# A change to a kernel

A Trainium2 kernel in raw Bass. Each change is traced through the code before it is run; then its result is given, and at the end why.

## The inputs

From the reference program:

~~~python
kernel_name = 'mk_cond_seq_d4_seqx_r8_7a886b'
~~~

The reference program's inputs, by name, type and shape:

~~~text
x: float32 [16, 128, 128]
itok_B_0_15: int32 [16]
itok_B_34_63: int32 [16]
fside_Bx16xSxS_0: float32 [16, 16, 128, 128]
itok_B_0_7: int32 [16]
itok_B_6_14: int32 [16]
mask_Bx1xSxS_bk0: bool [16, 1, 128, 128]
L0_cond_down_W: float32 [32, 128]
L0_cond_down_b: float32 [32]
L0_cond_up_W: float32 [128, 32]
L0_cond_up_b: float32 [128]
L0_cond_expert_W: float32 [16, 32, 32]
L0_cond_expert_b: float32 [16, 32]
L0_cond_domain_emb: float32 [16, 32]
L0_cond_ln_gamma: float32 [128]
L0_cond_ln_beta: float32 [128]
L1_cond_W_ada: float32 [128, 256]
L1_cond_b_ada: float32 [256]
L1_cond_Wq: float32 [128, 128]
L1_cond_bq: float32 [128]
L1_cond_Wk: float32 [128, 128]
L1_cond_bk: float32 [128]
L1_cond_Wv: float32 [128, 128]
L1_cond_bv: float32 [128]
L1_cond_Wo: float32 [128, 128]
L1_cond_bo: float32 [128]
L1_cond_W1: float32 [128, 512]
L1_cond_b1: float32 [512]
L1_cond_W2: float32 [512, 128]
L1_cond_b2: float32 [128]
L1_cond_g2: float32 [128]
L1_cond_beta2: float32 [128]
L2_cond_Wi: float32 [8, 128, 512]
L2_cond_bi: float32 [8, 512]
L2_cond_Wo: float32 [8, 512, 128]
L2_cond_bo: float32 [8, 128]
L2_cond_gamma: float32 [8, 128]
L2_cond_beta: float32 [8, 128]
L3_cond_ln_g: float32 [128]
L3_cond_ln_b: float32 [128]
L3_cond_subj_emb: float32 [32, 64]
L3_cond_hyp_w1: float32 [64, 128]
L3_cond_hyp_b1: float32 [128]
L3_cond_hyp_w2: float32 [128, 128]
L3_cond_hyp_b2: float32 [128]
L3_cond_sty_w1: float32 [128, 64]
L3_cond_sty_b1: float32 [64]
L3_cond_sty_w2: float32 [64, 256]
L3_cond_sty_b2: float32 [256]
L3_cond_router_w: float32 [128, 8]
L3_cond_exp_w1: float32 [8, 128, 512]
L3_cond_exp_b1: float32 [8, 512]
L3_cond_exp_w2: float32 [8, 512, 128]
L3_cond_exp_b2: float32 [8, 128]
~~~

## The kernel

This version passes the check below. Parts that the changes do not touch are left out, as marked.

~~~python
from contextlib import ExitStack
import numpy as np
import concourse.bass as bass
from concourse import mybir
F32, BF16, F32R = mybir.dt.float32, mybir.dt.bfloat16, mybir.dt.float32r
I32, U32, U8 = mybir.dt.int32, mybir.dt.uint32, mybir.dt.uint8
ALU = mybir.AluOpType
ACT = mybir.ActivationFunctionType
AX = mybir.AxisListType.X
B, S, D = 16, 128, 128
GB = 4
NG, GT = B // GB, GB * S
A0, E0 = 32, 16
H, DH = 16, 8
HQ = 4
NQ = H // HQ
FF, FC = 512, 4
E2, E3 = 8, 8
SUB, SE = 32, 64
N_CONST, N_EARLY, N_WEIGHT = 200, 1632, 1832
CW = 32
C_VECTORS = 14
MASKED = -1.0e30
Q_PIECES = (0, 0, 1, 1, 0, 2)
K_PIECES = (0, 1, 0, 1, 2, 0)
TWO_PI_PARTS = (6.28125, 0.0019340515136718750, 1.2556659146e-06)
ROUNDER = 12582912.0
SETUP_ID2 = 11
SETUP_ONEHOT = 14
SETUP_ANGLE = 22
SETUP_WSEL = 24
SETUP_ADA = 31
def wait_apart(eng, sem, value, met, met_value):
    value = value if isinstance(value, int) else eng.to_reg(value)
    eng.wait_ge(met, met_value)
    eng.wait_ge(sem, value)
def after_start(eng, sem, value):
    if not (isinstance(value, int) and value <= 0):
        eng.wait_ge(sem, value)
class Chain:
    def __init__(self, eng, sem, base=0):
        self.eng, self.sem, self.base, self.n = eng, sem, base, 0
    def did(self, ins):
        ins.then_inc(self.sem, 1)
        self.n += 1
    def join(self):
        self.eng.wait_ge(self.sem, self.base + self.n)
    def join_apart(self, met, met_value):
        wait_apart(self.eng, self.sem, self.base + self.n, met, met_value)
    def step(self, ins):
        self.did(ins)
        self.join()
def program(nc, t, out):
    ctx = ExitStack()
    with ctx:
        build(nc, ctx, t, out)
def build(nc, ctx, dram, out):
    def sb(name, shape, dt=F32):
        return ctx.enter_context(nc.sbuf_tensor(name, shape, dt))
    def sem(name):
        return ctx.enter_context(nc.semaphore(name))
# ... lines 62 to 123 left out
    with nc.sbuf_tensor("w1e", [128, 4096], F32) as w1e, \
            nc.sbuf_tensor("v_rows", [S, B, D], F32) as v_rows, \
            nc.sbuf_tensor("y_rows", [S, B, D], F32) as y_rows, \
            nc.sbuf_tensor("query_stack", [128, 2 * H * GT], BF16) as query_stack, \
            nc.sbuf_tensor("key_stack", [128, 2 * H * GT], BF16) as key_stack:
# ... lines 129 to 148 left out
    ps = ctx.enter_context(nc.psum_tensor("ps", [128, 8, 512], F32))
    scr = nc.dram_tensor("qk_pieces", [2, 3, 128, B * S], BF16).ap()
    def bank4(n):
        return ps[:, n, :].rearrange("p (a b) -> p a b", a=4)
    IOTA, FREQ, PHASE, TURN = (cst[:, i:i + 1] for i in range(4))
# ... lines 154 to 156 left out
    def flat(x):
        return x.rearrange("p b d -> p (b d)")
    def col(i, n=128):
        return cols[0:n, i:i + 1]
# ... lines 161 to 186 left out
    att_v, l0_v, ffn_v, side_v = sem("att_v"), sem("l0_v"), sem("ffn_v"), sem("side_v")
# ... lines 188 to 190 left out
    experts_loaded, xs_staged = sem("experts_loaded"), sem("xs_staged")
    xs_ready, xs_psum, hf_ready = sem("xs_ready"), sem("xs_psum"), sem("hf_ready")
    w1_psum, ff_ready, w2_psum, x3_ready, x2b_ready = (sem("w1_psum"), sem("ff_ready"), sem("w2_psum"),
                                                       sem("x3_ready"), sem("x2b_ready"))
# ... lines 195 to 203 left out
    FIRST, EARLY, WEIGHTS = 16 * 4, 16, 16 * 2
    @block.sync
    def _(sp):
        x_dram = dram["x"].rearrange("b s d -> s b d")
        def load_bias(b, j):
            sp.dma_start(biasx[:, j, :, :], dram["attn_bias"][b]).then_inc(bias_loaded[j], 16)
        def load_x(g):
            sp.dma_start(x_in[:, g * GB:(g + 1) * GB, :], x_dram[:, g * GB:(g + 1) * GB, :]).then_inc(x_loaded[g], 16)
# ... lines 212 to 224 left out
        def store_pieces(g, which):
            sp.wait_ge(piece3[which], g + 1)
            sp.dma_start(scr[which, :, :, g * GT:(g + 1) * GT].rearrange("p d t -> d p t"),
                         pieces[which][:, :, :]).then_inc(pieces_out[which], 16)
        def load_stack(g, par):
            for which, st_, pcs in ((0, qst, Q_PIECES), (1, kst, K_PIECES)):
                for c, p in enumerate(pcs):
                    sp.dma_start(st_[DH * c:DH * c + DH, par, :, :],
                                 scr[which, p, :, bass.ts(g, GT)].rearrange("(h r) t -> r h t", r=DH)
                                 ).then_inc(stack_in, 16)
# ... lines 235 to 244 left out
        def load_group(g):
            if not (isinstance(g, int) and g == 1):
                sp.wait_ge(scores_ready, (g - 1) * GB * NQ)
            sp.wait_ge(stack_in, g * 12 * 16)
            load_stack(g, g % 2)
            for j in range(GB):
                sp.wait_ge(xt_ready, ((g - 1) * GB + j + 1) * NQ)
                load_bias(g * GB + j, j)
# ... lines 253 to 259 left out
        def load_l2(b, j):
            e = sp.value_load(id2[0:1, bass.ds(b, 1)], min_val=0, max_val=E2 - 1)
            sp.dma_start(w2slot[j], dram["l2_w"][e]).then_inc(w2_loaded[j], 16)
        def load_rows2(b, j):
            e = sp.value_load(id2[0:1, bass.ds(b, 1)], min_val=0, max_val=E2 - 1)
            sp.dma_start(rows2[:, j, :, :], dram["l2_rows"][e].partition_broadcast(128)).then_inc(rows2_loaded, 16)
# ... lines 266 to 270 left out
        def refill(g):
            for j in range(GB):
                wait_apart(sp, wo2_psum, (g - 1) * GB + j + 1, setup_v, SETUP_ID2)
                load_l2(g * GB + j, j)
            wait_apart(sp, x4_ready, g, setup_v, SETUP_ID2)
            for j in range(GB):
                load_rows2(g * GB + j, j)
        out_rows = out.rearrange("b s d -> s b d")
        def store(g):
            sp.wait_ge(m_acc, (g + 1) * E3 * GB)
            sp.dma_start(out_rows[:, bass.ts(g, GB), :], x4[:, bass.ts(g, GB), :]).then_inc(stored, 16)
# ... lines 282 to 289 left out
    def _(pe):
        def mm(o, l, r, start=True, stop=True, **kw):
            return pe.matmul(o, l, r, start=start, stop=stop, **kw)
        def turn_x(g):
            pe.wait_ge(x_loaded[g], 16)
            if g >= 2:
                pe.wait_ge(xT_ready, g - 1)
            for j in range(GB):
                ins = pe.transpose(bank4(g % 2)[:, j, :], x_in[:, g * GB + j, :], ident[:, :])
            ins.then_inc(xT_psum, 1)
# ... lines 300 to 305 left out
        ins.then_inc(setup_pe, 1)
        mm(ps[0:A0, 5, 0:B], sel_small[0:E0, 64:96], oh[0:E0, 0, :], stop=False)
        mm(ps[0:A0, 5, 0:B], sel_small[0:E0, 96:128], oh[0:E0, 1, :], start=False).then_inc(setup_pe, 1)
        turn_x(2)
        turn_x(3)
# ... lines 311 to 315 left out
        def adapt(g):
            pe.wait_ge(gelu_ready, g + 1)
            if g >= 2:
                pe.wait_ge(eT_ready, g - 1)
            for j in range(GB):
                b = g * GB + j
                ins = mm(ps[0:A0, 4 + g % 2, j * S:(j + 1) * S], wsel[:, b, :], hT[:, b * S:(b + 1) * S])
            ins.then_inc(exp_psum, 1)
        def up(g):
            pe.wait_ge(eT_ready, g + 1)
            if g >= 2:
                pe.wait_ge(up_read, g - 1)
            for j in range(GB):
                b = g * GB + j
                ins = mm(bank4(6 + g % 2)[:, j, :], eT[:, b * S:(b + 1) * S], w_up[:, :])
            ins.then_inc(up_psum, 1)
# ... lines 332 to 361 left out
        def turn_x1(g):
            pe.wait_ge(xn1_ready, g + 1)
            if g >= 2:
                pe.wait_ge(yT_ready, g - 1)
            for j in range(GB):
                ins = pe.transpose(bank4(g % 2)[:, j, :], xn1[:, g * GB + j, :], ident[:, :])
            ins.then_inc(yT_psum, 1)
        turn_x1(0)
        for g in range(NG):
# ... lines 371 to 382 left out
            for j in range(GB):
                bank = 4 + 2 * (g % 2) + j // 2
                here = ps[:, bank, (j % 2) * 256:(j % 2) * 256 + 256]
                mm(here, yT[g % 2][:, j, :], w_vi[:, :], stop=False)
                ins = mm(here, ones[:, :], rows[0:1, 2:4, :].rearrange("p a d -> p (a d)"), start=False)
            ins.then_inc(vy_psum, 1)
        def scores(tn, gn, jn, q):
            if q == 0 and jn == 0:
                pe.wait_ge(stack_in, (gn + 1) * 12 * 16)
            if not (isinstance(tn, int) and 4 * tn + q < 2):
                pe.wait_ge(scores_read, NQ * tn + q - 1)
            par = gn % 2
            for i in range(HQ):
                h = q * HQ + i
                ins = mm(bank4(q % 2)[:, i, :], qst[:, par, h, jn * S:(jn + 1) * S],
                         kst[:, par, h, jn * S:(jn + 1) * S])
            ins.then_inc(scores_ready, 1)
        def turn(t, j, q):
            if not (isinstance(t, int) and 4 * t + q < 2):
                pe.wait_ge(exp_ready, NQ * t + q - 1)
            for i in range(HQ):
                pe.matmul(bank4(2 + q % 2)[:, i, :], biasx[:, j, q * HQ + i, :], ident[:, :], start=(i == 0),
                          stop=False, is_transpose=True, skip_group_check=True)
            for i in range(HQ):
                ins = mm(bank4(2 + q % 2)[:, i, :], msel[:, q * HQ + i:q * HQ + i + 1].to_broadcast([128, S]), mT[:, :], start=False,
                         stop=True, skip_group_check=True)
            ins.then_inc(xt_ready, 1)
        def values(t, j, q):
            pe.wait_ge(exp_ready, NQ * t + q + 1)
            if q == 0:
                pe.wait_ge(vaug_ready, t + 1)
                if not (isinstance(t, int) and t == 0):
                    pe.wait_ge(ctxs_ready, t)
            for i in range(HQ):
                ins = mm(ps[CW * i:CW * i + CW, 4, q * S:(q + 1) * S], vaug[j % 2][:, q * HQ + i, :],
                         pT[q % 2][:, i, :], tile_position=(0, CW * i))
            ins.then_inc(pv_done, 1)
        def project_a(t):
            pe.wait_ge(ctxs_ready, t + 1)
            if not (isinstance(t, int) and t == 0):
                pe.wait_ge(ctxn_ready, t)
            for q in range(NQ):
                ins = pe.transpose(bank4(6)[:, q, :], ctxs[:, q, :], ident[:, :])
            ins.then_inc(ctxn_psum, 1)
        def project_b(t):
            pe.wait_ge(ctxn_ready, t + 1)
            if not (isinstance(t, int) and t == 0):
                pe.wait_ge(x2_ready, t)
            pe.transpose(ps[:, 7, 0:128], ctxn[:, :], ident[:, :]).then_inc(ctx2_psum, 1)
        def project_c(t):
            pe.wait_ge(ctx2_ready, t + 1)
            mm(ps[:, 7, 128:256], ctx2T[:, :], w_o[:, :]).then_inc(wo_psum, 1)
        def attend(t, g, j, first=False, ahead=2):
            one, two = ((t + k, g if j + k < GB else g + 1, (j + k) % GB) for k in (1, 2))
            pe.wait_ge(mp_ready, t + 1)
            if not first:
                pe.wait_ge(mT_ready, t)
            pe.transpose(ps[:, 5, 0:64].bitcast(BF16), mp[:, :], identb[:, :]).then_inc(mT_psum, 1)
# ... lines 441 to 443 left out
            turn(t, j, 0)
            if not first:
                project_a(t - 1)
            turn(t, j, 1)
            if ahead >= 1:
                scores(*one, 2)
            values(t, j, 0)
            if not first:
                project_b(t - 1)
            turn(t, j, 2)
            if ahead >= 1:
                scores(*one, 3)
            values(t, j, 1)
            if not first:
                project_c(t - 1)
            turn(t, j, 3)
# ... lines 460 to 475 left out
        for j in range(GB):
            attend(B - GB + j, NG - 1, j, ahead=GB - 1 - j)
        def turn_x2(n, bank=6):
            if isinstance(n, int):
                pe.wait_ge(xs_ready, n + 1)
            else:
                pe.wait_ge(xs_staged, n - 1)
            for j in range(GB):
                x = xs1[:, n * GB + j, :] if isinstance(n, int) else xs_slot[:, j, :]
                ins = pe.transpose(bank4(bank)[:, j, :], x, ident[:, :])
            ins.then_inc(xs_psum, 1)
        def ff_hidden(n, chunks):
            pe.wait_ge(hf_ready, n + 1)
            for c in chunks:
                if c >= 2:
                    pe.wait_ge(ff_ready, FC * n + c - 1)
                mm(ps[:, 4 + c % 2, :], w_1[:, c * 128:(c + 1) * 128], flat(hf)).then_inc(w1_psum, 1)
        def ff_out(n):
            pe.wait_ge(ff_ready, FC * (n + 1))
            after_start(pe, e_acc, n)
            for j in range(GB):
                for c in range(FC):
                    ins = mm(bank4(7)[:, j, :], ff1T[:, c, j * S:(j + 1) * S], w_2[:, c, :],
                             start=(c == 0), stop=(c == FC - 1))
            ins.then_inc(w2_psum, 1)
        def turn_x3(n):
            pe.wait_ge(x3_ready, n + 1)
            for j in range(GB):
                ins = pe.transpose(bank4(6)[:, j, :], x3[:, j, :], ident[:, :])
            ins.then_inc(x3T_psum, 1)
        def l2_hidden(n, j):
            if j == 0:
                pe.wait_ge(x3T_ready, n + 1)
            pe.wait_ge(w2_loaded[j], 16 * (n + 1))
            if j >= 2:
                pe.wait_ge(h2_ready, GB * n + j - 1)
            for c in range(FC):
                ins = mm(bank4(4 + j % 2)[:, c, :], w2slot[j][:, c * 128:(c + 1) * 128], x3T[:, j, :])
            ins.then_inc(wi_psum, 1)
        def l2_out(n, j):
            pe.wait_ge(h2_ready, GB * n + j + 1)
            for c in range(FC):
                ins = mm(bank4(7)[:, j, :], h2T[j % 2][:, c, :], w2slot[j][:, 512 + c * 128:512 + (c + 1) * 128],
                         start=(c == 0), stop=(c == FC - 1))
            ins.then_inc(wo2_psum, 1)
        def turn_x4(n):
            pe.wait_ge(e_xs, n + 1)
            for j in range(GB):
                ins = pe.transpose(bank4(6)[:, j, :], xs3[:, j, :], ident[:, :])
            ins.then_inc(e_psum, 1)
        def router(n):
            pe.wait_ge(e_hfs, n + 1)
            for j in range(GB):
                ins = mm(ps[:, 7, j * E3:(j + 1) * E3], hfs[:, j, :], w_r[:, :])
            ins.then_inc(e_logit, 1)
        def turn_gates(n):
            pe.wait_ge(e_comb, n + 1)
            for j in range(GB):
                ins = pe.transpose(ps[0:E3, 6, j * S:(j + 1) * S], combs[:, j, :], ident[:, :])
            ins.then_inc(e_combT, 1)
        def gated_bias(n):
            pe.wait_ge(e_cT, n + 1)
            for j in range(GB):
                ins = mm(bank4(7)[:, j, :], combT[:, j * S:(j + 1) * S], be2[:, :])
            ins.then_inc(e_b2, 1)
        def hidden(m, e, chunks):
            if e == 0 and chunks[0] == 0:
                pe.wait_ge(e_hcols, m + 1)
            for c in chunks:
                after_start(pe, m_hid, FC * (m * E3 + e) + c - 1)
                w = slice(e * FF + c * 128, e * FF + (c + 1) * 128)
                low, high = w1e_low[:, w], w1e_high[:, w]
                tokens = bass.ts(m, GT)
                mm(ps[:, c % 2, :], low, hcols[:, tokens], stop=False)
                mm(ps[:, c % 2, :], high, hcols_low[:, tokens], start=False, stop=False)
                mm(ps[:, c % 2, :], high, hcols[:, tokens], start=False).then_inc(m_w1, 1)
        def output(m, e, sequences):
            if sequences[0] == 0:
                pe.wait_ge(m_hid, FC * (m * E3 + e + 1))
                after_start(pe, m_acc, GB * (m * E3 + e - 1))
            for j in sequences:
                for c in range(FC):
                    ins = mm(bank4(2 + e % 2)[:, j, :], ffT[e % 2][:, c, j * S:(j + 1) * S], w2e[:, e, c, :],
                             start=(c == 0), stop=(c == FC - 1))
            if sequences[-1] == GB - 1:
                ins.then_inc(m_w2, 1)
        def side_by_side(n, m):
            side = n is not None
            first, second = (0, 1), (2, 3)
            hidden(m, 0, first)
            router(m)
            if side:
                turn_x2(n)
            hidden(m, 0, second)
            hidden(m, 1, first)
            if side:
                ff_hidden(n, first)
            output(m, 0, first)
            turn_gates(m)
            hidden(m, 1, second)
            if side:
                ff_hidden(n, second)
            output(m, 0, second)
            gated_bias(m)
            hidden(m, 2, first)
            output(m, 1, first)
            hidden(m, 2, second)
            if side:
                ff_out(n)
            output(m, 1, second)
            if side:
                turn_x3(n)
            hidden(m, 3, first)
            output(m, 2, first)
            if side:
                l2_hidden(n, 0)
                l2_hidden(n, 1)
            hidden(m, 3, second)
            if side:
                l2_out(n, 0)
                l2_hidden(n, 2)
                l2_out(n, 1)
                l2_hidden(n, 3)
                l2_out(n, 2)
            output(m, 2, second)
            if side:
                l2_out(n, 3)
            for e in range(4, E3):
                hidden(m, e, first)
                output(m, e - 1, first)
                hidden(m, e, second)
                if side and e == 6:
                    turn_x4(n)
                output(m, e - 1, second)
            output(m, E3 - 1, first + second)
        pe.wait_ge(scores_read, NQ * B)
        project_a(B - 1)
        turn_x2(0, 0)
        pe.wait_ge(mT_ready, B)
        project_b(B - 1)
        ff_hidden(0, (0,))
        project_c(B - 1)
        ff_hidden(0, (1, 2, 3))
        pe.wait_ge(x2_ready, B)
        pe.wait_ge(exp_ready, NQ * B)
        ff_out(0)
        turn_x3(0)
        l2_hidden(0, 0)
        for j in range(1, GB):
            l2_hidden(0, j)
            l2_out(0, j - 1)
        l2_out(0, GB - 1)
        turn_x4(0)
        pe.wait_ge(experts_loaded, 32)
        pe.wait_ge(w1e_split, E3)
        side_by_side(1, 0)
        with pe.Fori(2, NG) as n:
            side_by_side(n, n - 1)
        side_by_side(None, NG - 1)
    @block.scalar
    def _(act):
        def affine(o, i, scale, bias):
            return act.activation(o, i, ACT.Identity, scale=scale, bias=bias)
        act.preload_act_table(ACT.Gelu)
        for g in range(NG):
            act.wait_ge(xT_psum, g + 1)
            act.activation(xT[:, g * GT:(g + 1) * GT], ps[:, g % 2, :], ACT.Copy).then_inc(xT_ready, 1)
        for g in range(NG):
            act.wait_ge(down_psum, g + 1)
            act.activation(hT[:, g * GT:(g + 1) * GT], ps[0:A0, 2 + g % 2, :], ACT.Gelu,
                           bias=col(C_DOWN, A0)).then_inc(gelu_ready, 1)
        act.wait_ge(setup_v, SETUP_ANGLE)
        act.activation(tmp[:, 6, :], tmp[:, 5, :], ACT.Sin).then_inc(l_act, 1)
        act.wait_ge(l_act, 1)
        act.activation(tmp[:, 7, :], tmp[:, 6, :], ACT.Silu).then_inc(setup_a, 1)
        act.wait_ge(setup_pe, 3)
        act.activation(hyp[0:SE, 0, :], ps[0:SE, 1, 96:112], ACT.Copy).then_inc(setup_a, 1)
        act.wait_ge(setup_pe, 5)
        act.activation(hyp[:, 1, :], ps[:, 1, 112:128], ACT.Relu, bias=col(C_HB1)).then_inc(setup_a, 1)
        act.wait_ge(setup_pe, 6)
        affine(hyp[:, 2, :], ps[:, 1, 128:144], 1.0, col(C_HB2)).then_inc(setup_a, 1)
        act.wait_ge(setup_pe, 7)
        act.activation(hyp[0:64, 3, :], ps[0:64, 1, 144:160], ACT.Relu, bias=col(C_SB1, 64)).then_inc(setup_a, 1)
        act.wait_ge(setup_pe, 8)
        affine(sty[:, 2, :], ps[:, 1, 160:176], 1.0, col(C_SG)).then_inc(l_act, 1)
        affine(sty[:, 1, :], ps[:, 1, 176:192], 1.0, col(C_SB)).then_inc(setup_a, 1)
        act.wait_ge(setup_v, SETUP_ADA)
        act.preload_act_table(ACT.Exp)
        def scale_mask(t, j):
            act.activation(mneg[j][:, :], mask[:, bass.ds(t, 1), :].rearrange("p a k -> p (a k)"), ACT.Copy,
                           scale=MASKED).then_inc(mneg_ready, 1)
        act.wait_ge(mask_loaded, 16)
        scale_mask(0, 0)
        scale_mask(1, 1)
        scale_mask(2, 2)
        def modulate(g):
            act.wait_ge(yT_psum, g + 1)
            if g >= 2:
                act.wait_ge(vy_psum, g - 1)
            for j in range(GB):
                b = g * GB + j
                ins = affine(yT[g % 2][:, j, :], bank4(g % 2)[:, j, :], ada[:, 0, b:b + 1], ada[:, 1, b:b + 1])
            ins.then_inc(yT_ready, 1)
        modulate(0)
        for g in range(NG):
            for which, cb, sc in ((0, C_BQ, DH ** -0.5), (1, C_BK, 1.0)):
                act.wait_ge(qk_psum, 2 * g + which + 1)
                if g >= 1:
                    act.wait_ge(piece3[which], g)
                    act.wait_ge(pieces_out[which], 16 * g)
                affine(pieces[which][:, 0, :], ps[:, 2 + which, :], sc, col(cb))
                affine(qkf[which][:, :], ps[:, 2 + which, :], sc, col(cb)).then_inc(qkf_ready, 1)
            if g < NG - 1:
                modulate(g + 1)
            act.wait_ge(vy_psum, g + 1)
            b0 = 4 + 2 * (g % 2)
            vy = ps[:, b0:b0 + 2, :].rearrange("p n (j c) -> p (n j) c", j=2)
            act.activation(v_rows[:, g * GB:(g + 1) * GB, :], vy[:, :, 0:D], ACT.Copy)
            act.activation(y_rows[:, g * GB:(g + 1) * GB, :], vy[:, :, D:2 * D], ACT.Copy).then_inc(vy_read, 1)
        def context_out(t):
            act.wait_ge(pv_done, NQ * (t + 1))
            if not (isinstance(t, int) and t == 0):
                act.wait_ge(ctxn_psum, t)
            act.activation(ctxs[:, :, :], bank4(4), ACT.Copy).then_inc(ctxs_ready, 1)
        def context_turned(t):
            act.wait_ge(ctx2_psum, t + 1)
            if not (isinstance(t, int) and t == 0):
                act.wait_ge(wo_psum, t)
            act.activation(ctx2T[:, :], ps[:, 7, 0:128], ACT.Copy).then_inc(ctx2_ready, 1)
        def exponent(t, q):
            act.wait_ge(xt_ready, NQ * t + q + 1)
            if not (isinstance(t, int) and 4 * t + q < 2):
                act.wait_ge(pv_done, NQ * t + q - 1)
            act.activation(pT[q % 2], bank4(2 + q % 2), ACT.Exp).then_inc(exp_ready, 1)
        def attend(t, j, first=False, ahead=3):
            act.wait_ge(mT_psum, t + 1)
            if not first:
                act.wait_ge(xt_ready, NQ * t)
            act.activation(mT[:, :], ps[:, 5, 0:64].bitcast(BF16), ACT.Copy).then_inc(mT_ready, 1)
            if not first:
                context_out(t - 1)
            exponent(t, 0)
            if ahead >= 3:
                if not first:
                    act.wait_ge(bias_masked, t)
                scale_mask(t + 3, (j + 3) % GB)
            exponent(t, 1)
            if not first:
                context_turned(t - 1)
            exponent(t, 2)
            exponent(t, 3)
        for j in range(GB):
            attend(j, j, first=(j == 0))
        with act.Fori(1, NG - 1) as g:
            for j in range(GB):
                attend(g * GB + j, j)
        for j in range(GB):
            attend(B - GB + j, j, ahead=GB - 1 - j)
        def x2_turned(n, bank=6):
            act.wait_ge(xs_psum, n + 1)
            affine(hf, bank4(bank), col(C_G2), col(C_BETA2)).then_inc(hf_ready, 1)
        def ff_hidden(n, chunks):
            for c in chunks:
                act.wait_ge(w1_psum, FC * n + c + 1)
                act.activation(ff1T[:, c, :], ps[:, 4 + c % 2, :], ACT.Gelu_apprx_sigmoid,
                               bias=col(C_B1 + c)).then_inc(ff_ready, 1)
        def x3_turned(n):
            act.wait_ge(x3T_psum, n + 1)
            act.activation(x3T, bank4(6), ACT.Copy).then_inc(x3T_ready, 1)
        def l2_hidden(n, j):
            act.wait_ge(wi_psum, GB * n + j + 1)
            if j >= 2:
                act.wait_ge(wo2_psum, GB * n + j - 1)
            for c in range(FC):
                ins = act.activation(h2T[j % 2][:, c, :], bank4(4 + j % 2)[:, c, :], ACT.Gelu,
                                     bias=bi2[:, c, bass.ds(n * GB + j, 1)])
            ins.then_inc(h2_ready, 1)
        def x4_turned(n):
            act.wait_ge(e_psum, n + 1)
            affine(hl, bank4(6), col(C_LNG), col(C_LNB)).then_inc(e_hl, 1)
        def gate_tanh(n):
            act.wait_ge(e_top, n + 1)
            act.activation(gate[:, 1, :], gate[:, 0, :], ACT.Tanh, scale=0.5).then_inc(e_gate, 1)
        def gates_turned(n):
            act.wait_ge(e_combT, n + 1)
            act.activation(combT[:, :], ps[0:E3, 6, :], ACT.Copy).then_inc(e_cT, 1)
        def hidden(m, e, chunks=range(FC)):
            if chunks[0] == 0:
                after_start(act, m_w2, m * E3 + e - 1)
            for c in chunks:
                act.wait_ge(m_w1, FC * (m * E3 + e) + c + 1)
                act.activation(ffT[e % 2][:, c, :], ps[:, c % 2, :], ACT.Relu,
                               bias=b1e[:, e * FC + c:e * FC + c + 1]).then_inc(m_hid, 1)
        def side_by_side(n, m):
            side = n is not None
            first, second = (0, 1), (2, 3)
            hidden(m, 0, first)
            if side:
                x2_turned(n)
            gate_tanh(m)
            hidden(m, 0, second)
            hidden(m, 1, first)
            if side:
                ff_hidden(n, first)
            gates_turned(m)
            hidden(m, 1, second)
            if side:
                ff_hidden(n, second)
            hidden(m, 2)
            if side:
                x3_turned(n)
            hidden(m, 3, first)
            if side:
                l2_hidden(n, 0)
                l2_hidden(n, 1)
            hidden(m, 3, second)
            if side:
                l2_hidden(n, 2)
                l2_hidden(n, 3)
            for e in range(4, 7):
                hidden(m, e)
            if side:
                x4_turned(n)
            hidden(m, 7)
        context_out(B - 1)
        x2_turned(0, 0)
        context_turned(B - 1)
        ff_hidden(0, range(FC))
        act.wait_ge(scores_ready, NQ * B)
        act.wait_ge(experts_loaded, 32)
        for e in range(0, E3, 4):
            act.activation(w1e_high[:, e * FF:(e + 4) * FF], w1e[:, e * FF:(e + 4) * FF], ACT.Copy).then_inc(w1e_rounded, 1)
        x3_turned(0)
        for j in range(GB):
            l2_hidden(0, j)
        act.wait_ge(l_act, 2)
        act.activation(sty[:, 3, :], sty[:, 2, :], ACT.Abs).then_inc(l_act, 1)
        act.wait_ge(l_act, 3)
        act.activation(sty[:, 3, :], sty[:, 3, :], ACT.Exp, scale=-1.0).then_inc(l_act, 1)
        act.wait_ge(l_act, 4)
        act.activation(sty[:, 3, :], sty[:, 3, :], ACT.Ln, bias=1.0).then_inc(l_act, 1)
        x4_turned(0)
        side_by_side(1, 0)
        with act.Fori(2, NG) as n:
            side_by_side(n, n - 1)
        side_by_side(None, NG - 1)
    def rsqrt(ch, v, var, eps, n):
        ve, a, y = rs[:, 0, 0:n], rs[:, 1, 0:n], rs[:, 3, 0:n]
        ch.step(v.tensor_scalar(ve, var, eps, None, ALU.add))
        ch.step(v.tensor_scalar(a.bitcast(I32), ve.bitcast(I32), 1, None, ALU.logical_shift_right))
        ch.step(v.tensor_scalar(y.bitcast(I32), a.bitcast(I32), -1.0, float(0x5F3759DF), ALU.mult, ALU.add))
        for _ in range(3):
            ch.step(v.tensor_tensor(a, y, y, ALU.mult))
            ch.step(v.scalar_tensor_tensor(out=a, in0=a, scalar=-0.5, in1=ve, op0=ALU.mult, op1=ALU.mult))
            ch.step(v.scalar_tensor_tensor(out=y, in0=a, scalar=1.5, in1=y, op0=ALU.add, op1=ALU.mult))
    def norm_stats(ch, v, src, eps, n=GB):
        for j in range(n):
            ch.did(v.bn_stats(st[:, j, :], src(j)))
        ch.join_apart(first_loaded, FIRST)
        for j in range(n):
            ch.did(v.bn_aggr(mv[:, j, :], st[:, j, :]))
        ch.join()
        rsqrt(ch, v, mv[:, 0:n, 1], eps, n)
    def apply_norm(v, o, i, j):
        return v.tensor_scalar(o, i, mv[:, j, 0:1], rs[:, 3, j:j + 1], ALU.subtract, ALU.mult)
    @block.vector
    def _(v):
        ch = Chain(v, setup_v)
        v.wait_ge(first_loaded, FIRST)
        ch.step(v.tensor_copy(idf[:, 0:4, :], ids[:, :, :]))
        id0, tim, i2, i3 = (idf[:, i, :] for i in range(4))
        ch.did(v.tensor_scalar(idf[:, 4, :], id0, 0.0, float(E0 - 1), ALU.max, ALU.min))
        ch.did(v.tensor_scalar(idf[:, 7, :], id0, -float(E0), None, ALU.add))
        ch.did(v.tensor_scalar(tmp[:, 0, :], tim, 40.0, FREQ, ALU.mult, ALU.mult))
        ch.did(v.tensor_scalar(i2, i2, 0.0, float(E2 - 1), ALU.max, ALU.min))
        ch.did(v.tensor_scalar(i3, i3, 0.0, float(SUB - 1), ALU.max, ALU.min))
        ch.join()
        ch.did(v.tensor_tensor(idf[:, 5, :], idf[:, 4, :], id0, ALU.is_equal))
        ch.did(v.tensor_scalar(oh[:, 1, :], idf[:, 4, :], IOTA, None, ALU.is_equal))
        ch.did(v.tensor_scalar(oh[:, 2, :], i2, IOTA, None, ALU.is_equal))
        ch.did(v.tensor_scalar(oh[:, 3, :], i3, IOTA, None, ALU.is_equal))
        ch.did(v.tensor_copy(id2[:, :], i2[0:1, :]))
        ch.join()
        assert ch.n == SETUP_ID2, ch.n
        ch.step(v.tensor_tensor(idf[:, 6, :], idf[:, 7, :], idf[:, 5, :], ALU.mult))
        ch.step(v.tensor_scalar(idf[:, 6, :], idf[:, 6, :], float(E0), None, ALU.add))
        ch.step(v.tensor_scalar(oh[:, 0, :], idf[:, 6, :], IOTA, None, ALU.is_equal))
        assert ch.n == SETUP_ONEHOT, ch.n
        ch.step(v.tensor_scalar(tmp[:, 1, :], tmp[:, 0, :], 1.0 / (2.0 * np.pi), TURN, ALU.mult, ALU.add))
        ch.step(v.tensor_scalar(tmp[:, 2, :], tmp[:, 1, :], ROUNDER, None, ALU.add))
        ch.step(v.tensor_scalar(tmp[:, 2, :], tmp[:, 2, :], -ROUNDER, None, ALU.add))
        for part in TWO_PI_PARTS:
            ch.step(v.scalar_tensor_tensor(out=tmp[:, 0, :], in0=tmp[:, 2, :], scalar=-part, in1=tmp[:, 0, :],
                                           op0=ALU.mult, op1=ALU.add))
        ch.step(v.tensor_scalar(tmp[:, 0, :], tmp[:, 0, :], PHASE, float(np.float32(3.1415925)), ALU.add, ALU.min))
        ch.step(v.tensor_scalar(tmp[:, 5, :], tmp[:, 0, :], -float(np.float32(3.1415925)), None, ALU.max))
        assert ch.n == SETUP_ANGLE, ch.n
        v.wait_ge(setup_pe, 1)
        ch.did(v.tensor_copy(wsel[:, :, :], ps[0:A0, 4, :].rearrange("p (o b) -> p b o", o=A0)))
        v.wait_ge(setup_pe, 2)
        ch.did(v.tensor_copy(domb[:, :], ps[0:A0, 5, 0:B]))
        assert ch.n == SETUP_WSEL, ch.n
        def adaptive():
            v.wait_ge(setup_pe, 4)
            ch.did(v.tensor_copy(bi2[:, :, :], ps[:, 0, 32:32 + FC * B].rearrange("p (c b) -> p c b", c=FC)))
            ch.did(v.tensor_scalar(ada[:, 0, :], ps[:, 0, 0:B], col(C_ADA0), 1.0, ALU.add, ALU.add))
            ch.did(v.tensor_scalar(ada[:, 1, :], ps[:, 0, B:2 * B], col(C_ADA1), None, ALU.add))
            ch.did(v.tensor_scalar(col(C_BQ), col(C_BQ), DH ** -0.5, None, ALU.mult))
            assert ch.n == SETUP_ADA, ch.n
        def all_masked():
            v.wait_ge(mask_loaded, 16)
            ch.step(v.tensor_reduce(nanfix[:, :], mask[:, :, :], AX, ALU.min))
            ch.step(v.tensor_scalar(nanfix[:, :], nanfix[:, :], 3.0e38, 3.0e38, ALU.mult, ALU.mult))
            ch.step(v.tensor_scalar(nanfix[:, :], nanfix[:, :], 0.0, None, ALU.mult))
        lc = Chain(v, l0_v)
        def domain_bias(g):
            v.wait_ge(exp_psum, g + 1)
            v.tensor_tensor(eT[0:A0, g * GT:(g + 1) * GT].rearrange("p (b s) -> p b s", b=GB),
                            ps[0:A0, 4 + g % 2, :].rearrange("p (b s) -> p b s", b=GB),
                            domb[:, g * GB:(g + 1) * GB].unsqueeze(2).to_broadcast([A0, GB, S]),
                            ALU.add).then_inc(eT_ready, 1)
# ... lines 897 to 916 left out
        def project_in(g):
            v.wait_ge(qkf_ready, 2 * g + 1)
            whole, p = qkf[0][:, :], pieces[0]
            pc.step(v.tensor_tensor(whole, whole, p[:, 0, :], ALU.subtract))
            pc.step(v.tensor_copy(p[:, 1, :], whole))
            v.tensor_tensor(p[:, 2, :], whole, p[:, 1, :], ALU.subtract).then_inc(piece3[0], 1)
# ... lines 923 to 939 left out
        NATT = 3
        def attend(t, j, first):
            for q in range(NQ):
# ... lines 943 to 949 left out
                ins.then_inc(scores_read, 1)
                if q == 1 and not (isinstance(t, int) and t < 2):
                    divide(t - 2)
            v.wait_ge(scores_read, NQ * (t + 1))
            if not first:
                v.wait_ge(mT_psum, t)
            m, n = mx[:, j % 2, :], NATT * t
# ... lines 957 to 964 left out
            v.wait_ge(mp_ready, t + 1)
            if not (isinstance(t, int) and t < 2):
                finish(t - 2)
        def divide(t):
            v.wait_ge(ctxn_psum, t + 1)
            if not (isinstance(t, int) and t == 0):
                v.wait_ge(ctx2_psum, t)
            nat = bank4(6).rearrange("p q (i r) -> p (q i) r", i=HQ)
            v.tensor_scalar(den[:, :], nat[:, :, DH], nanfix[:, bass.ds(t, 1)], None, ALU.add).then_inc(den_v, 1)
            v.wait_ge(den_v, 2 * t + 1)
            v.reciprocal(rden[:, :], den[:, :]).then_inc(den_v, 1)
            v.wait_ge(den_v, 2 * t + 2)
            v.tensor_tensor(ctxn[:, :].rearrange("p (h r) -> p h r", h=H), nat[:, :, 0:DH],
                            rden[:, :].unsqueeze(2).to_broadcast([S, H, DH]), ALU.mult).then_inc(ctxn_ready, 1)
        def finish(t):
            v.wait_ge(wo_psum, t + 1)
            v.tensor_tensor(x2[:, bass.ds(t, 1), :].rearrange("p a d -> p (a d)"), ps[:, 7, 128:256],
                            y_rows[:, bass.ds(t, 1), :].rearrange("p a d -> p (a d)"), ALU.add).then_inc(x2_ready, 1)
        N_NORM = 23
        def norm_x2(g):
            nc_ = Chain(v, ffn_v, N_NORM * g)
            row = lambda x, j: x[:, g * GB + j, :]
            v.wait_ge(x2_ready, GB * (g + 1))
            norm_stats(nc_, v, lambda j: row(x2, j), 1e-5)
            for j in range(GB):
                ins = apply_norm(v, row(xs1, j), row(x2, j), j)
                if j < GB - 1:
                    nc_.did(ins)
            ins.then_inc(xs_ready, 1)
            v.wait_ge(xs_ready, g + 1)
            assert nc_.n == N_NORM, nc_.n
        for j in range(GB):
            attend(j, j, j == 0)
        with v.Fori(1, NG) as g:
            for j in range(GB):
                attend(g * GB + j, j, False)
        divide(B - 2)
        norm_x2(0)
# ... lines 1003 to 1005 left out
        def residual3(n):
            v.wait_ge(w2_psum, n + 1)
            v.wait_ge(x2b_ready, n + 1)
            v.tensor_tensor(x3, bank4(7), x2[:, bass.ts(n, GB), :], ALU.add).then_inc(x3_ready, 1)
        def norm4(sc, n):
            v.wait_ge(wo2_psum, GB * (n + 1))
            v.wait_ge(x3_ready, n + 1)
            v.tensor_tensor(r3, bank4(7), x3, ALU.add).then_inc(r3_sum, 1)
            v.wait_ge(r3_sum, n + 1)
            v.wait_ge(rows2_loaded, 16 * GB * (n + 1))
            sc.step(v.tensor_tensor(r3, r3, rows2[:, :, 0, :], ALU.add))
            norm_stats(sc, v, lambda j: r3[:, j, :], 1e-12)
            for j in range(GB):
                sc.did(v.scalar_tensor_tensor(out=r3[:, j, :], in0=r3[:, j, :], scalar=mv[:, j, 0:1],
                                              in1=rows2[:, j, 1, :], op0=ALU.subtract, op1=ALU.mult))
            sc.join()
            for j in range(GB):
                ins = v.scalar_tensor_tensor(out=x4[:, bass.ds(n * GB + j, 1), :].rearrange("p a d -> p (a d)"),
                                             in0=r3[:, j, :], scalar=rs[:, 3, j:j + 1], in1=rows2[:, j, 2, :],
                                             op0=ALU.mult, op1=ALU.add)
                if j < GB - 1:
                    sc.did(ins)
            ins.then_inc(x4_ready, 1)
            v.wait_ge(x4_ready, n + 1)
        def norm_l3(sc, n):
            row = lambda j: x4[:, bass.ds(n * GB + j, 1), :].rearrange("p a d -> p (a d)")
            norm_stats(sc, v, row, 1e-5)
            for j in range(GB):
                ins = apply_norm(v, xs3[:, j, :], row(j), j)
                if j < GB - 1:
                    sc.did(ins)
            ins.then_inc(e_xs, 1)
            v.wait_ge(e_xs, n + 1)
        def token_norm(sc, n):
            v.wait_ge(e_hl, n + 1)
            norm_stats(sc, v, lambda j: hl[:, j, :], 1e-8)
            sl = bass.ts(n, GB)
            sc.step(v.tensor_tensor(rs[:, 3, 0:GB], rs[:, 3, 0:GB], sty[:, 0, sl], ALU.mult))
            sc.step(v.tensor_tensor(rs[:, 1, 0:GB], mv[:, 0:GB, 0], rs[:, 3, 0:GB], ALU.mult))
            sc.step(v.tensor_tensor(rs[:, 2, 0:GB], sty[:, 1, sl], rs[:, 1, 0:GB], ALU.subtract))
            for j in range(GB):
                ins = v.tensor_scalar(hfs[:, j, :], hl[:, j, :], rs[:, 3, j:j + 1], rs[:, 2, j:j + 1], ALU.mult, ALU.add)
                if j < GB - 1:
                    sc.did(ins)
            ins.then_inc(e_hfs, 1)
            v.wait_ge(e_hfs, n + 1)
            v.wait_ge(xs_psum, n + 1)
            sc.step(v.tensor_copy(hcols[:, bass.ts(n, GT)], flat(hfs)))
            v.tensor_tensor(hcols_low[:, bass.ts(n, GT)], flat(hfs), hcols[:, bass.ts(n, GT)].bitcast(F32),
                            ALU.subtract).then_inc(e_hcols, 1)
# ... lines 1056 to 1061 left out
                sc.did(v.max_index(topi[:, j, :], top[:, j, :], ps[:, 7, j * E3:(j + 1) * E3]))
            sc.join()
            sc.did(v.tensor_copy(topf[:, :, :], topi[:, :, :]))
            v.tensor_tensor(gate[:, 0, :], top[:, :, 1], top[:, :, 0], ALU.subtract).then_inc(e_top, 1)
            v.wait_ge(e_gate, n + 1)
            sc.did(v.tensor_scalar(gate[:, 2, :], gate[:, 1, :], -0.5, 0.5, ALU.mult, ALU.add))
            sc.did(v.tensor_scalar(gate[:, 3, :], gate[:, 1, :], 0.5, 0.5, ALU.mult, ALU.add))
            sc.join()
            for j in range(GB):
                sc.did(v.tensor_scalar(combs[:, j, :], iota8[:, :], topf[:, j, 0:1], gate[:, 2, j:j + 1],
                                       ALU.is_equal, ALU.mult))
                sc.did(v.tensor_scalar(comb2[:, j, :], iota8[:, :], topf[:, j, 1:2], gate[:, 3, j:j + 1],
                                       ALU.is_equal, ALU.mult))
            sc.join()
            v.tensor_tensor(combs[:, :, :], combs[:, :, :], comb2[:, :, :], ALU.add).then_inc(e_comb, 1)
            v.wait_ge(e_comb, n + 1)
            sc.step(v.tensor_copy(comb[:, bass.ts(n, GB), :], combs[:, :, :]))
        def add_bias(n):
            v.wait_ge(e_b2, n + 1)
            v.tensor_tensor(x4[:, bass.ts(n, GB), :], bank4(7), x4[:, bass.ts(n, GB), :], ALU.add).then_inc(e_acc, 1)
            v.wait_ge(e_acc, n + 1)
        def add_expert(m, e):
            v.wait_ge(m_w2, m * E3 + e + 1)
            if e:
                v.wait_ge(m_acc, GB * (m * E3 + e))
            for j in range(GB):
                b = m * GB + j
                row = x4[:, bass.ds(b, 1), :].rearrange("p a d -> p (a d)")
                v.scalar_tensor_tensor(out=row, in0=bank4(2 + e % 2)[:, j, :],
                                       scalar=comb[:, bass.ds(b, 1), e], in1=row,
                                       op0=ALU.mult, op1=ALU.add).then_inc(m_acc, 1)
        N_NORMS, N_PICK = 78, 20
        def side_by_side(n, m):
            side = n is not None
            sc = Chain(v, side_v, N_NORMS + (N_NORMS + N_PICK) * m)
            pick(sc, m)
            assert sc.n == N_PICK, sc.n
            add_bias(m)
            add_expert(m, 0)
            if side:
                residual3(n)
            add_expert(m, 1)
            add_expert(m, 2)
            if side:
                norm4(sc, n)
            add_expert(m, 3)
            if side:
                norm_l3(sc, n)
            add_expert(m, 4)
            add_expert(m, 5)
            if side:
                token_norm(sc, n)
                assert sc.n == N_PICK + N_NORMS, sc.n
            add_expert(m, 6)
            add_expert(m, 7)
        sc = Chain(v, side_v)
        norm_x2(1)
        residual3(0)
        norm_x2(2)
        norm_x2(3)
        norm4(sc, 0)
        v.wait_ge(l_act, 5)
        fc = Chain(v, style_v)
        fc.step(v.scalar_tensor_tensor(out=sty[:, 0, :], in0=sty[:, 2, :], scalar=0.0, in1=sty[:, 3, :],
                                       op0=ALU.max, op1=ALU.add))
        fc.step(v.tensor_scalar(sty[:, 0, :], sty[:, 0, :], 1e-8, None, ALU.add))
        norm_l3(sc, 0)
        token_norm(sc, 0)
        assert sc.n == N_NORMS, sc.n
        side_by_side(1, 0)
        with v.Fori(2, NG) as n:
            side_by_side(n, n - 1)
        side_by_side(None, NG - 1)
    @block.gpsimd
    def _(pool):
        ms = Chain(pool, memsets)
        ms.step(pool.memset(w2_area[32:33, 0:2048], 1.0))
        ms.step(pool.memset(ones[:, :], 1.0))
        for stack in (query_stack, key_stack):
            ms.step(pool.memset(stack[:, :].bitcast(U32), 0))
        pool.wait_ge(first_loaded, FIRST)
        ms.step(pool.tensor_copy(identb[:, :], ident[:, :]))
        ms.step(pool.tensor_copy(msel[:, :], hsel))
        ms.step(pool.memset(mp[:, :], 0.0))
        for p in range(2):
            ms.step(pool.memset(vaug[p][:, :, :], 0.0))
            ms.step(pool.memset(vaug[p][:, :, DH:DH + 1], 1.0))
        pool.wait_ge(weights_loaded, WEIGHTS)
        po, pk = Chain(pool, pool_own), Chain(pool, pieces_p)
        def scale_x1(g):
            pool.wait_ge(xa_ready, g + 1)
            sl = slice(g * GB, (g + 1) * GB)
            po.step(pool.tensor_tensor(x1[:, sl, :], xn1[:, sl, :], rows[:, 0:1, :].to_broadcast([S, GB, D]), ALU.mult))
            pool.tensor_tensor(x1[:, sl, :], x1[:, sl, :], rows[:, 1:2, :].to_broadcast([S, GB, D]),
                               ALU.add).then_inc(x1_ready, 1)
            pool.wait_ge(x1_ready, g + 1)
        def key_pieces(g):
            pool.wait_ge(qkf_ready, 2 * g + 2)
            whole, p = qkf[1][:, :], pieces[1]
            pk.step(pool.tensor_tensor(whole, whole, p[:, 0, :], ALU.subtract))
            pk.step(pool.tensor_copy(p[:, 1, :], whole))
            pool.tensor_tensor(p[:, 2, :], whole, p[:, 1, :], ALU.subtract).then_inc(piece3[1], 1)
            pool.wait_ge(piece3[1], g + 1)
        def mask_bias(t, j):
            pool.wait_ge(mneg_ready, t + 1)
            pool.wait_ge(bias_loaded[j], 4 * (t - j + GB))
            pool.tensor_tensor(biasx[:, j, :, :], biasx[:, j, :, :], mneg[j][:, :].unsqueeze(1).to_broadcast([S, H, S]),
                               ALU.add).then_inc(bias_masked, 1)
            pool.wait_ge(bias_masked, t + 1)
        def values(t, j, early):
            if not early:
                pool.wait_ge(pv_done, NQ * (t - 1))
            pool.tensor_copy(vaug[j % 2][:, :, 0:DH],
                             v_rows[:, bass.ds(t, 1), :].rearrange("p a (h r) -> p (a h) r", h=H)).then_inc(vaug_ready, 1)
            pool.wait_ge(vaug_ready, t + 1)
        scale_x1(0)
        scale_x1(1)
        mask_bias(0, 0)
        scale_x1(2)
        key_pieces(0)
        scale_x1(3)
        key_pieces(1)
        key_pieces(2)
        mask_bias(1, 1)
        key_pieces(3)
        pool.wait_ge(vy_read, NG)
        for j in range(1, GB):
            if j >= 2:
                mask_bias(j, j)
            values(j - 1, j - 1, j < 3)
        with pool.Fori(1, NG) as g:
            for j in range(GB):
                mask_bias(g * GB + j, j)
                values(g * GB + j - 1, (j - 1) % GB, False)
        values(B - 1, B - 1, False)
        def residual_bias(n):
            pool.wait_ge(xs_ready, n + 1)
            pool.tensor_tensor(x2[:, bass.ts(n, GB), :], x2[:, bass.ts(n, GB), :],
                               rows[:, 4:5, :].to_broadcast([S, GB, D]), ALU.add).then_inc(x2b_ready, 1)
            pool.wait_ge(x2b_ready, n + 1)
        residual_bias(0)
        for c in range(E3):
            w = slice(c * FF, (c + 1) * FF)
            pool.wait_ge(w1e_rounded, c // 4 + 1)
            pool.tensor_tensor(w1e_low[:, w], w1e[:, w], w1e_high[:, w].bitcast(F32), ALU.subtract
                               ).then_inc(w1e_split, 1)
            pool.wait_ge(w1e_split, c + 1)
        residual_bias(1)
        with pool.Fori(2, NG) as n:
            pool.wait_ge(xs_psum, n)
            pool.tensor_copy(xs_slot, xs1[:, bass.ts(n, GB), :]).then_inc(xs_staged, 1)
            pool.wait_ge(xs_staged, n - 1)
            residual_bias(n)
OUT_SHAPE = (B, S, D)
def kernel(**inputs):
    import concourse.bacc as bacc
    from concourse.bass_utils import run_bass_kernel_spmd
    def arr(name):
        return np.asarray(inputs[name])
    def column(v):
        n = v.shape[0]
        if n > 128:
            return v.reshape(-1, 128).T
        c = np.zeros((128, 1), v.dtype)
        c[:n, 0] = v
        return c
    def beside(*arrays):
        return np.concatenate([np.concatenate([a, np.zeros((128 - a.shape[0], a.shape[1]), a.dtype)], 0)
                               for a in arrays], 1)
    l0, l1, l2, l3 = "L0_cond_", "L1_cond_", "L2_cond_", "L3_cond_"
    half = D // 2
    freq = np.exp(np.arange(half, dtype=np.float32) * np.float32(-np.log(10000.0) / (half - 1))).astype(np.float32)
    cc = np.zeros((128, 32), np.float32)
    cc[:, 0] = np.arange(128)
    cc[:, 1] = np.concatenate([freq, freq])
    cc[half:, 2] = np.float32(np.pi / 2)
    cc[half:, 3] = 0.25
    for p in range(3):
        cc[p * H:(p + 1) * H, 8:8 + H] = np.eye(H)
    vectors = beside(*[column(c) for c in (
        arr(l0 + "down_b"), arr(l1 + "b_ada")[:D], arr(l1 + "b_ada")[D:], arr(l1 + "bq"), arr(l1 + "bk"),
        arr(l1 + "g2"), arr(l1 + "beta2"), arr(l3 + "ln_g"), arr(l3 + "ln_b"), arr(l3 + "hyp_b1"),
        arr(l3 + "hyp_b2"), arr(l3 + "sty_b1"), arr(l3 + "sty_b2")[:D], arr(l3 + "sty_b2")[D:], arr(l1 + "b1"))],
        np.zeros((128, 32 - (C_VECTORS + FC)), np.float32))
    data = {
        "x": arr("x"),
        "attn_bias": arr("fside_Bx16xSxS_0").transpose(0, 2, 1, 3),
        "mask": np.ascontiguousarray(arr("mask_Bx1xSxS_bk0")[:, 0].transpose(1, 0, 2)),
        "ids": np.stack([arr("itok_B_0_15"), arr("itok_B_34_63"), arr("itok_B_0_7"), arr("itok_B_6_14")], 0),
        "consts": beside(np.eye(128, dtype=np.float32), cc, np.tile(np.arange(8, dtype=np.float32), (128, 1)), vectors),
        "adapters": np.concatenate([arr(l0 + "expert_W").reshape(E0, A0 * A0),
                                    np.eye(A0, dtype=np.float32).reshape(1, -1)], 0),
        "early": beside(
            arr(l0 + "down_W").T, np.concatenate([arr(l0 + "up_W").T, arr(l0 + "up_b")[None]], 0),
            beside(arr(l3 + "subj_emb"), arr(l0 + "expert_b"), arr(l0 + "domain_emb")),
            arr(l2 + "bi"), arr(l3 + "hyp_w1"), arr(l3 + "hyp_w2"), arr(l3 + "sty_w1"), arr(l3 + "sty_w2"),
            arr(l1 + "W_ada")),
        "weights": beside(
            arr(l1 + "Wq"), arr(l1 + "Wk"), arr(l1 + "Wv"), np.eye(128, dtype=np.float32), arr(l1 + "Wo"),
            arr(l1 + "W1"), arr(l1 + "W2").reshape(FC, 128, D).transpose(1, 0, 2).reshape(128, FC * D),
            arr(l3 + "router_w"), arr(l3 + "exp_b2"), arr(l3 + "exp_b1").reshape(E3 * FC, 128).T),
        "exp_w1": arr(l3 + "exp_w1"),
        "exp_w2": arr(l3 + "exp_w2").reshape(E3, FC, 128, D).transpose(2, 0, 1, 3),
        "l2_w": np.concatenate([arr(l2 + "Wi"), arr(l2 + "Wo").reshape(E2, FC, 128, D).transpose(0, 2, 1, 3)
                                .reshape(E2, 128, FC * D)], 2),
        "l2_rows": np.stack([arr(l2 + "bo"), arr(l2 + "gamma"), arr(l2 + "beta")], 1),
        "rows": np.stack([arr(l0 + "ln_gamma"), arr(l0 + "ln_beta"), arr(l1 + "bv"), arr(l1 + "bo"), arr(l1 + "b2")], 0),
    }
    nc = bacc.Bacc("TRN2", target_bir_lowering=False, num_devices=1)
    arrays, aps = {}, {}
    for name, a in data.items():
        a = np.ascontiguousarray(a)
        arrays[f"in_{name}"] = a
        aps[name] = nc.dram_tensor(f"in_{name}", a.shape, mybir.dt.from_np(a.dtype), kind="ExternalInput").ap()
    out = nc.dram_tensor("out_0", OUT_SHAPE, F32, kind="ExternalOutput").ap()
# ... lines 1277 to 1279 left out
~~~

## The check

Each version is built for the chip and then run in the instruction-level simulator with its race detector on. The run must end, and the outputs must be finite and agree with the reference within bounds. A version can fail by a data race, a semaphore race, a deadlock, NaN or inf, wrong values, a read of memory that it has not written, or a refusal by the build. The simulator fills memory that was never written with NaN and refuses most reads of bytes that still belong to an earlier tile.

## Change 1, to the kernel above

~~~diff
--- before.py
+++ after.py
@@ -559,21 +559,21 @@
                              start=(c == 0), stop=(c == FC - 1))
             if sequences[-1] == GB - 1:
                 ins.then_inc(m_w2, 1)
-        def side_by_side(n, m):
+        def side_by_side(n, m, begun=False):
             side = n is not None
             first, second = (0, 1), (2, 3)
             hidden(m, 0, first)
             router(m)
-            if side:
+            if side and not begun:
                 turn_x2(n)
             hidden(m, 0, second)
             hidden(m, 1, first)
-            if side:
+            if side and not begun:
                 ff_hidden(n, first)
             output(m, 0, first)
             turn_gates(m)
             hidden(m, 1, second)
-            if side:
+            if side and not begun:
                 ff_hidden(n, second)
             output(m, 0, second)
             gated_bias(m)
@@ -625,10 +625,12 @@
             l2_hidden(0, j)
             l2_out(0, j - 1)
         l2_out(0, GB - 1)
+        turn_x2(1)
+        ff_hidden(1, range(FC))
         turn_x4(0)
         pe.wait_ge(experts_loaded, 32)
         pe.wait_ge(w1e_split, E3)
-        side_by_side(1, 0)
+        side_by_side(1, 0, begun=True)
         with pe.Fori(2, NG) as n:
             side_by_side(n, n - 1)
         side_by_side(None, NG - 1)
@@ -766,20 +768,20 @@
                 act.wait_ge(m_w1, FC * (m * E3 + e) + c + 1)
                 act.activation(ffT[e % 2][:, c, :], ps[:, c % 2, :], ACT.Relu,
                                bias=b1e[:, e * FC + c:e * FC + c + 1]).then_inc(m_hid, 1)
-        def side_by_side(n, m):
+        def side_by_side(n, m, begun=False):
             side = n is not None
             first, second = (0, 1), (2, 3)
             hidden(m, 0, first)
-            if side:
+            if side and not begun:
                 x2_turned(n)
             gate_tanh(m)
             hidden(m, 0, second)
             hidden(m, 1, first)
-            if side:
+            if side and not begun:
                 ff_hidden(n, first)
             gates_turned(m)
             hidden(m, 1, second)
-            if side:
+            if side and not begun:
                 ff_hidden(n, second)
             hidden(m, 2)
             if side:
@@ -808,6 +810,8 @@
         x3_turned(0)
         for j in range(GB):
             l2_hidden(0, j)
+        x2_turned(1)
+        ff_hidden(1, range(FC))
         act.wait_ge(l_act, 2)
         act.activation(sty[:, 3, :], sty[:, 2, :], ACT.Abs).then_inc(l_act, 1)
         act.wait_ge(l_act, 3)
@@ -815,7 +819,7 @@
         act.wait_ge(l_act, 4)
         act.activation(sty[:, 3, :], sty[:, 3, :], ACT.Ln, bias=1.0).then_inc(l_act, 1)
         x4_turned(0)
-        side_by_side(1, 0)
+        side_by_side(1, 0, begun=True)
         with act.Fori(2, NG) as n:
             side_by_side(n, n - 1)
         side_by_side(None, NG - 1)
@@ -1120,12 +1124,12 @@
         norm_x2(2)
         norm_x2(3)
         norm4(sc, 0)
+        norm_l3(sc, 0)
         v.wait_ge(l_act, 5)
         fc = Chain(v, style_v)
         fc.step(v.scalar_tensor_tensor(out=sty[:, 0, :], in0=sty[:, 2, :], scalar=0.0, in1=sty[:, 3, :],
                                        op0=ALU.max, op1=ALU.add))
         fc.step(v.tensor_scalar(sty[:, 0, :], sty[:, 0, :], 1e-8, None, ALU.add))
-        norm_l3(sc, 0)
         token_norm(sc, 0)
         assert sc.n == N_NORMS, sc.n
         side_by_side(1, 0)
@@ -1209,6 +1213,7 @@
         residual_bias(1)
         with pool.Fori(2, NG) as n:
             pool.wait_ge(xs_psum, n)
+            pool.wait_ge(xs_ready, n + 1)
             pool.tensor_copy(xs_slot, xs1[:, bass.ts(n, GB), :]).then_inc(xs_staged, 1)
             pool.wait_ge(xs_staged, n - 1)
             residual_bias(n)
~~~

### Trace

1. The hunks in order.
   - PE `side_by_side` gains `begun`, which skips `turn_x2(n)` (bank 6, `xs_psum`) and both `ff_hidden` halves (banks 4 and 5, `w1_psum`).
   - PE adds `turn_x2(1)` and `ff_hidden(1, range(FC))` after `l2_out(0, 3)` and before `turn_x4(0)`, then calls `side_by_side(1, 0, begun=True)`.
   - ACT gets the same flag, which skips `x2_turned` (`hf`, `hf_ready`) and `ff_hidden` (`ff1T`, `ff_ready`).
   - ACT adds `x2_turned(1)` and `ff_hidden(1, range(FC))` after `l2_hidden(0, 3)` and before the `sty` work.
   - DVE moves `norm_l3(sc, 0)` ahead of `v.wait_ge(l_act, 5)`.
   - Pool adds `pool.wait_ge(xs_ready, n + 1)` before the copy into `xs_slot`.

2. Are semaphore counts preserved? On PE, `xs_psum` goes 1 (n=0), 2 (early n=1), then 3 and 4 in the loop. `w1_psum` is 4 after n=0 and 8 after n=1. On ACT, `hf_ready` reaches 2 and `ff_ready` reaches 8. The skipped and added calls match one for one, so `side_by_side(2, 1)` starts from the old counts. The last call has `n` None and skips as before.

3. Is bank 6 free for `turn_x2(1)`? It held `turn_x3(0)`, read by `x3_turned(0)`, which increments `x3T_ready`. PE passed `pe.wait_ge(x3T_ready, n + 1)` with value 1 in `l2_hidden(0, 0)`. The source `xs1` group 1 is guarded by `pe.wait_ge(xs_ready, n + 1)`, value 2, raised by the last apply of `norm_x2(1)`. The Trainium skill's VectorE page describes a queue of strict FIFO order with a pipeline drain per operation. The earlier three rows also come from that engine. The bank is free and the data are written.

4. Does `turn_x4(0)` then overwrite bank 6 while ACT reads it? ACT `x2_turned(1)` reads bank 6 and increments `hf_ready` to 2. PE `ff_hidden(1, ...)` waits for 2 before `turn_x4(0)`. Closed. Next, `turn_gates(0)` writes bank 6 after `e_comb` 1, which lies behind `e_hfs` and so behind `e_hl`, the ACT read of `turn_x4(0)`. The skipped `hf_ready` wait was already met.

5. Banks 4 and 5. `ff_hidden(1, ...)` writes bank 4 for c=0 and bank 5 for c=1 without an `ff_ready` wait. Their last readers are ACT `l2_hidden(0, 2)` and `(0, 3)`. `l2_out(0, 3)` waits `h2_ready` 4, incremented by the last activation of j=3. For c=2 the wait is `ff_ready` 5, and for c=3 it is 6; ACT raises them after reading chunks 0 and 1. At `side_by_side`, `l2_hidden(1, 0)` needs bank 4 after ACT read c=2, and `l2_hidden(1, 1)` needs bank 5 after c=3: `ff_out(1)` waits `ff_ready` 8 first. Closed.

6. `hf` and `ff1T` on ACT. `x2_turned(1)` rewrites `hf`, read by PE `ff_hidden(0)`. ACT waited `w1_psum` up to 4 before, so those reads ended. `ff1T` was read by `ff_out(0)`. ACT passed `x3T_psum` 1 in `x3_turned(0)`, and PE reaches that transpose only after `x3_ready` 1, which DVE raises after `w2_psum` 1. `ff_out(0)` has finished. `ff1T` for n=1 then stays until `ff_out(1)`, and no other printed line writes it between. It holds `ff_ready` 8, as required.

7. Bank 7 and DVE `norm4(0)`. The early PE work does not write bank 7. `router(0)` does, after `e_hfs` 1, which is behind `norm4`. `ff_out(1)` comes after `e_acc` 1. Closed.

8. Can the new order hang? PE `turn_x2(1)` needs `xs_ready` 2, from `norm_x2(1)`, which stands before `residual3(0)` on DVE and needs only attention results and its chain waits. ACT `x2_turned(1)` needs `xs_psum` 2; PE reaches it after `h2_ready` 4, which ACT raised earlier. Both `ff_hidden` calls alternate over two banks. ACT then waits `l_act` 2, 3 and 4, from its own work, and reaches 5. DVE `norm4(0)` needs `wo2_psum` 4, raised before the added PE calls. `norm_l3` raises `e_xs` 1, PE does `turn_x4(0)`, ACT waits `e_psum` 1. DVE waits `l_act` 5 with no dependence of ACT's `sty` work on DVE work behind that wait. There is no cycle.

9. The moved `norm_l3(sc, 0)`. It follows `norm4(sc, 0)`, which ended with `v.wait_ge(x4_ready, n + 1)`, so its `x4` rows have landed. The `sc` order is norm4, norm_l3, token_norm, as before, so chain values and the `N_NORMS` assertion hold. `fc` uses another semaphore and only `sty`, and both steps join before `token_norm` reads `sty[:, 0, sl]`. `mv` and `rs` are rewritten by `token_norm` after the `e_xs` wait.

10. Pool. Formerly `xs_psum` 2 came after `router(0)`, which implied `norm_x2(2)` and `norm_x2(3)` were done. Now it can come while DVE has not finished `norm_x2(2)`. Could the copy read `xs1` group 2 too early? For n=2 the added wait is `xs_ready` 3, and for n=3 it is 4: these are the increments of the matching norms. Reuse of `xs_slot` at n=3 waits `xs_psum` 3, after `turn_x2(2)`. `residual_bias(2)` now runs earlier, but waits `xs_ready` 3 itself, when `x2` group 2 has been read. `residual3(2)` waits `x2b_ready` 3. Closed.

11. `token_norm(0)` waits `xs_psum` 1, met; for n=1 it waits 2, now met early, and group 1 of `xs1` was indeed read by then. If `hcols` shares bytes with `xs1`, group 0 writes still follow its reader.

12. Storage placement is left out for `hf`, `ff1T`, `x3`, `r3`, `xs3`, `hl`, `hfs` and `xs_slot`. The early `hf`, `ff1T` and `xs_slot` writes may now overlap in time with `norm4(0)` and `norm_l3(0)`, and the `xs_slot` write also with `token_norm(0)`. Only shared bytes would make that a race, and no printed line shows sharing.

13. Operands keep their shapes and engines; `range(FC)` is only iterated in the `ff_hidden` functions. No new buffer is added.

14. The forecast is a pass. The riskiest new access is the Pool read of `xs1` group 2, closed by `pool.wait_ge(xs_ready, n + 1)`. The remaining risk is a data race through unseen aliasing of `hf`, `ff1T` or `xs_slot`.

Verdict before the run: it passes the check (chance of passing: 77 in 100).

### Result

The version passed the check.

## Why change 1 passed

A near version failed with a data race:

~~~text
RaceCondition: Single-core race (core 0)
READ(y_rows) without proper synchronization with prior op WRITE(y_rows) which is DVE instruction #917, but this READ is only synchronized with DVE instructions through #896.
Prior Instruction I-5859 : DVE TensorScalarPtr wait:S[ffn_v]>=66 out=[dt.float32@y_rows_set+1024:[[2048, 128], [1, 128]]] in=[dt.float32@x_in_set+1024:[[2048, 128], [1, 128]], dt.float32@mv_set:[[32, 128], [1, 1]], dt.float32@rs_set+48:[[64, 128], [1, 1]]] op0=AluOpType.subtract reverse0=False op1=AluOpType.mult reverse1=False apply_transpose=False is_tensor_scalar_addr=False is_scalar_tensor_tensor=False is_tensor_tensor_scan=False negate_second_output=False  update:S[ffn_v]++1
[cut]
~~~

From that version to this one:

~~~diff
--- before.py
+++ after.py
@@ -1214,4 +1214,5 @@
         with pool.Fori(2, NG) as n:
             pool.wait_ge(xs_psum, n)
+            pool.wait_ge(xs_ready, n + 1)
             pool.tensor_copy(xs_slot, xs1[:, bass.ts(n, GB), :]).then_inc(xs_staged, 1)
             pool.wait_ge(xs_staged, n - 1)
~~~

The change moves `turn_x2(1)` ahead of `turn_x4(0)`, so `xs_psum` can reach 2 before DVE has finished `norm_x2(2)`. Before the change, that transpose followed `router(0)`. The router's `e_hfs` wait placed it after `token_norm(0)`, and so after `norm_x2(2)` and `norm_x2(3)` in DVE's queue.

The Pool loop starts at n=2 with `pool.wait_ge(xs_psum, n)`, which therefore no longer covers its source. The line that keeps it right is `pool.wait_ge(xs_ready, n + 1)`: 3 for n=2 and 4 for n=3, each raised by the last apply of the matching norm.

The near version lacks only that line. Its message names a DVE subtract-and-multiply write at `y_rows_set+1024`. With 128 elements per sequence this is sequence 8, the first of group 2. Its wait `S[ffn_v]>=66` equals 2·23 + 20, the point where `norm_x2(2)` begins `apply_norm`. The output is thus `xs1`, stored in `y_rows`. The reader is not named; it is likely the Pool `tensor_copy(xs_slot, ...)`.

The rule comes from the message and the code: a read on another engine than the write needs a wait that covers the write it consumes.

On a chip. No chip run of this version is shown, and a pass in the simulator leaves that open.

The trace in hindsight. The forecast was right. Step 10 decided it: the old cover through `router(0)`, and the new values 3 and 4.

Step 3 misattributes its source. It says "VectorE page describes a queue of strict FIFO order"; the strict FIFO for DVE is stated on the TensorE and PSUM pages. The VectorE page gives the drain, and warns that it is not a data-visibility fence.

Steps 11 and 12 rested on left-out storage lines. The pass settles step 12's doubt for the checker only: no race through shared bytes of `hf`, `ff1T` or `xs_slot` was reported. The near version's message shows `xs1` placed in `y_rows`, an alias that the printed lines leave out.

To carry over. When a producer step is moved earlier on one engine, list every wait elsewhere on its semaphore and check which other writes that wait covered only through the old order. Here each such read needs a wait that covers its producer's write, as `xs_ready` gives for `xs1`.
